# A change to a kernel

A Trainium2 kernel in Tile for eight cores. Each change is traced through the code before it is run; then its result is given, and at the end why.

## The inputs

From the reference program:

~~~python
kernel_name = 'mk_recurrent_d1_jaxref_r2_4894c2'
_drawn_inputs = setup_float32
def setup_float32(seed: int=0):
    np.random.seed(seed)
    _w = jnp.asarray
    def _L0_attn_setup():
        import jax, jax.numpy as jnp
        import numpy as np
        LN_EPS = 1e-05
        key = jax.random.key(0)
        ks = jax.random.split(key, 5)
        B, S, E, H = (4, 512, 512, 16)
        sd = E ** (-0.5)
        return {'x': jax.random.normal(ks[0], (B, S, E), jnp.float32), 'Wq': jax.random.normal(ks[1], (E, E), jnp.float32) * sd, 'Wk': jax.random.normal(ks[2], (E, E), jnp.float32) * sd, 'Wv': jax.random.normal(ks[3], (E, E), jnp.float32) * sd, 'bias_table': jax.random.normal(ks[4], (2 * S - 1, H), jnp.float32) * 0.02, 'ln_gamma': jnp.ones((E,), jnp.float32), 'ln_beta': jnp.zeros((E,), jnp.float32)}
    _L0_attn_in = _L0_attn_setup()
    def _L0_ffn_setup():
        import jax, jax.numpy as jnp
        import numpy as np
        import math
        BETA = 0.9
        THRESHOLD = 1.0
        NUM_STEPS = 5
        ALPHA = 2.0
        @jax.custom_vjp
        def spike_fn(u):
            return (u > 0).astype(u.dtype)
        def _spike_fwd(u):
            return (spike_fn(u), u)
        def _spike_bwd(u, g):
            s = jnp.pi / 2.0 * ALPHA * u
            return (g * (ALPHA / 2.0) / (1.0 + s * s),)
        spike_fn.defvjp(_spike_fwd, _spike_bwd)
        key = jax.random.key(0)
        k1, k2, k3 = jax.random.split(key, 3)
        n_embd = 512
        x = jax.random.normal(k1, (4, 1024, n_embd), dtype=jnp.float32)
        W_fc = jax.random.normal(k2, (4 * n_embd, n_embd), dtype=jnp.float32) / math.sqrt(n_embd)
        W_proj = jax.random.normal(k3, (n_embd, 4 * n_embd), dtype=jnp.float32) / math.sqrt(4 * n_embd)
        return {'x': x, 'W_fc': W_fc, 'W_proj': W_proj}
    _L0_ffn_in = _L0_ffn_setup()
    _d = {'L0_attn_x': _L0_attn_in['x'], 'L0_attn_Wq': _L0_attn_in['Wq'], 'L0_attn_Wk': _L0_attn_in['Wk'], 'L0_attn_Wv': _L0_attn_in['Wv'], 'L0_attn_bias_table': _L0_attn_in['bias_table'], 'L0_attn_ln_gamma': _L0_attn_in['ln_gamma'], 'L0_attn_ln_beta': _L0_attn_in['ln_beta'], 'L0_ffn_W_fc': _L0_ffn_in['W_fc'], 'L0_ffn_W_proj': _L0_ffn_in['W_proj']}
    _x0 = _d['L0_attn_x']
    _d['L0_attn_x'] = jax.random.normal(jax.random.fold_in(jax.random.key(0), 1), (8, 1024, 512), dtype=_x0.dtype)
    del _x0
    return _d
def setup_float32(seed=0):
    import zlib
    import numpy as np
    out = dict(_drawn_inputs(seed))
    spreads = {'L0_attn_ln_gamma': (1.0, 0.2), 'L0_attn_ln_beta': (0.0, 0.1)}
    factors = {'L0_attn_Wq': 6.036, 'L0_attn_Wk': 5.863}
    for name, (base, spread) in spreads.items():
        noise = np.random.default_rng([zlib.crc32(name.encode()), seed]).standard_normal(out[name].shape)
        drawn = base * np.exp(spread * noise) if base else spread * noise
        out[name] = jnp.asarray(drawn.astype(out[name].dtype))
    for name, factor in factors.items():
        out[name] = (out[name] * factor).astype(out[name].dtype)
    return out
def setup_inputs():
    return {k: jnp.asarray(v).astype(jnp.bfloat16) for k, v in setup_float32(0).items()}
~~~

## The kernel

This version passes the check below.

~~~python
import contextlib
import numpy as np
import concourse.bass as bass
import concourse.tile as tile
from concourse import mybir
from concourse.masks import make_identity
BF = mybir.dt.bfloat16
F32 = mybir.dt.float32
I32 = mybir.dt.int32
U16 = mybir.dt.uint16
AF = mybir.ActivationFunctionType
ALU = mybir.AluOpType
PSUM = bass.MemoryType.PSUM
DRAM = bass.MemoryType.DRAM
S, E, H, D, F = 1024, 512, 16, 32, 2048
NB, EK, FT = 8, 4, 16
SCALE = E ** -0.5
LN_EPS = 1e-5
SHIFT = 4.0
SUM_LO, SUM_HI = 1e-30, 1e30
XW = 1152
TABW = 1280
MESH = ("core_a", "core_b", "hbm")
def input_shard_spec():
    return {
        "L0_attn_x": (MESH, None, None),
        "L0_attn_Wq": (("core_a", "core_b"), "hbm"),
        "L0_attn_Wk": (("core_a", "core_b"), "hbm"),
        "L0_attn_Wv": (("core_a", "core_b"), "hbm"),
        "L0_ffn_W_fc": (MESH, None),
        "L0_ffn_W_proj": (None, MESH),
    }
def _spike_count(y):
    mem = np.float32(0.0)
    count = 0
    for _ in range(5):
        reset = np.float32(1.0) if mem - np.float32(1.0) > 0 else np.float32(0.0)
        mem = np.float32(np.float32(np.float32(0.9) * mem) + y) - reset
        count += int(mem - np.float32(1.0) > 0)
    return count
def _spike_thresholds():
    found = []
    for k in range(1, 6):
        lo, hi = np.float32(0.0), np.float32(2.0)
        while np.nextafter(lo, hi) < hi:
            mid = np.float32((lo + hi) / np.float32(2.0))
            if _spike_count(mid) >= k:
                hi = mid
            else:
                lo = mid
        found.append(float(lo))
    return found
def kernel(tc, ins, outs):
    nc = tc.nc
    out = outs[0]
    x_in = ins["L0_attn_x"]
    groups = [list(range(8))]
    thresholds = _spike_thresholds()
    levels = [(k / 5.0) / (1.0 + np.exp(-k / 5.0)) for k in range(1, 6)]
    with contextlib.ExitStack() as stack:
        pool = lambda name, bufs, **kw: stack.enter_context(tc.tile_pool(name=name, bufs=bufs, **kw))
        const = pool("const", 1)
        small = pool("small", 8)
        work = pool("work", 2)
        ppool = pool("p", 26)
        xtoep = pool("xtoep", 2)
        gat = pool("gat", 2)
        dram = pool("dram", 1, space=DRAM)
        sc_pool = pool("sc", 3, space=PSUM)
        misc_pool = pool("misc", 2, space=PSUM)
        def misc(shape, dt=F32):
            return misc_pool.tile(shape, dt, name="misc", tag="misc")
        x_sb = const.tile([128, NB, E], BF, name="x_sb")
        wsh = ppool.tile([128, 3, 256], BF, name="wsh", tag="p")
        for i, nm in enumerate("kqv"):
            nc.scalar.dma_start(out=wsh[:, i, :], in_=ins["L0_attn_W" + nm][:, :])
        for t in range(NB):
            nc.sync.dma_start(out=x_sb[:, t, :], in_=x_in[0, t * 128:(t + 1) * 128, :])
        tab = work.tile([128, 8, H], BF, name="tab", tag="tab", bufs=1)
        rows = 2 * 512 - 1
        nc.scalar.dma_start(out=tab[:, 0:7, :], in_=ins["L0_attn_bias_table"][0:896, :].rearrange("(a p) h -> p a h", p=128))
        nc.scalar.dma_start(out=tab[0:127, 7, :], in_=ins["L0_attn_bias_table"][896:rows, :])
        fsh = ppool.tile([128, 2, 512], BF, name="fsh", tag="p")
        nc.scalar.dma_start(out=fsh[:], in_=ins["L0_ffn_W_fc"][:, :].rearrange("(i p) c -> p i c", p=128))
        psh = ppool.tile([128, 4, 256], BF, name="psh", tag="p")
        nc.scalar.dma_start(out=psh[:], in_=ins["L0_ffn_W_proj"][:, :].rearrange("(a p) c -> p a c", p=128))
        gamma = const.tile([128, E], BF, name="gamma")
        beta = const.tile([128, E], BF, name="beta")
        for t, nm in ((gamma, "gamma"), (beta, "beta")):
            nc.scalar.dma_start(out=t[:], in_=ins["L0_attn_ln_" + nm][:].unsqueeze(0).broadcast_to([128, E]))
        ident = const.tile([128, 128], BF, name="ident")
        make_identity(nc, ident[:])
        flip = const.tile([128, 128], BF, name="flip")
        nc.vector.tensor_copy(flip[:], ident[:, ::-1])
        negone = const.tile([128, 128], BF, name="negone")
        nc.vector.memset(negone[:], -1.0 / D)
        blk = const.tile([128, 128], BF, name="blk")
        nc.vector.memset(blk[:], 0.0)
        for j in range(4):
            nc.vector.memset(blk[32 * j:32 * j + 32, 32 * j:32 * j + 32], 1.0)
        nexpo = const.tile([128, 1], F32, name="nexpo")
        nc.gpsimd.memset(nexpo[:], -0.5)
        onecol = const.tile([128, 1], BF, name="onecol")
        nc.vector.memset(onecol[:], 1.0)
        def gather(dst, src):
            with tc.collective(replica_groups=groups, shared_outs=[dst[:]], sems=1) as cc:
                (recv,) = cc.sems
                inc = cc.remote_dma_broadcast_einops(dst[:], src, remote_sem=recv, repeat="R p f -> S p R f")
                cc.wait_inc(recv, inc, acquire=[dst[:]])
        wq_all = gat.tile([128, 8, 768], BF, name="wq_all", tag="big")
        wmine = ppool.tile([128, 3, 2, 128], BF, name="wmine", tag="p")
        ps = misc([128, 3, 2, 128], BF)
        for i in range(3):
            for j in range(2):
                nc.tensor.transpose(ps[:, i, j, :], wsh[:, i, j * 128:(j + 1) * 128], ident[:])
        nc.vector.tensor_copy(wmine[:], ps[:])
        gather(wq_all, wmine[:].rearrange("p i j c -> p (i j c)"))
        wview = wq_all[:].rearrange("p (a b) (i j c) -> p a b i j c", b=2, i=3, j=2)
        def wqkv(nm, g, e):
            return wview[:, g, e // 2, "kqv".index(nm), e % 2, :]
        xnT = const.tile([128, EK, S], BF, name="xnT")
        xnR = [ppool.tile([128, 2, 512], BF, name="xnR", tag="p") for _ in range(EK)]
        def norm_stats(src):
            st = small.tile([128, 6], F32, name="st", tag="st")
            nc.vector.bn_stats(st[:], src)
            mv = small.tile([128, 2], F32, name="mv", tag="mv")
            nc.vector.bn_aggr(mv[:], st[:])
            rstd = small.tile([128, 1], F32, name="rstd", tag="rstd")
            nc.gpsimd.tensor_scalar(rstd[:], mv[:, 1:2], LN_EPS, None, op0=ALU.add)
            nc.gpsimd.tensor_tensor(rstd[:], rstd[:], nexpo[:], op=ALU.pow)
            return mv, rstd
        for t in range(NB):
            mv, rstd = norm_stats(x_sb[:, t, :])
            xn = work.tile([128, E], BF, name="xn", tag="xn")
            nc.vector.tensor_scalar(xn[:], x_sb[:, t, :], mv[:, 0:1], rstd[:], op0=ALU.subtract, op1=ALU.mult)
            ps = sc_pool.tile([128, EK, 128], F32, name="xr", tag="sc")
            for e in range(EK):
                nc.tensor.matmul(ps[:, e, :], xn[:, e * 128:(e + 1) * 128], flip[:], start=e == 0, stop=e == EK - 1)
            for e in range(EK):
                nc.scalar.copy(xnR[e][:, t // 4, (t % 4) * 128:(t % 4 + 1) * 128], ps[:, e, :])
            ps = misc([128, EK, 128], BF)
            for e in range(EK):
                nc.tensor.transpose(ps[:, e, :], xn[:, e * 128:(e + 1) * 128], ident[:])
            nc.scalar.copy(xnT[:, :, t * 128:(t + 1) * 128], ps[:])
        kT = const.tile([128, 4, S], BF, name="kT")
        qT = const.tile([128, 4, S], BF, name="qT")
        kvar = const.tile([128, 4], F32, name="kvar")
        SH = {}
        def proj_k(g):
            yield 2.1
            for c in range(2):
                ps = misc([128, 512])
                for e in range(EK):
                    nc.tensor.matmul(ps[:], wqkv("k", g, e), xnR[e][:, c, :], start=e == 0, stop=e == EK - 1)
                nc.vector.tensor_copy(kT[:, g, c * 512:(c + 1) * 512], ps[:])
            junk = ppool.tile([128, S], BF, name="ksq", tag="p")
            ss = small.tile([128, 1], F32, name="ss", tag="ss")
            nc.vector.scalar_tensor_tensor(junk[:], kT[:, g, :], 1.0, kT[:, g, :], op0=ALU.mult, op1=ALU.mult, accum_out=ss[:])
            ssb = small.tile([128, 1], BF, name="ssb", tag="ssb")
            nc.vector.tensor_copy(ssb[:], ss[:])
            yield 0.1
            ps = misc([128, 1])
            nc.tensor.matmul(ps[:], blk[:], ssb[:], start=True, stop=True)
            nc.vector.tensor_scalar(kvar[:, g:g + 1], ps[:], SHIFT * SHIFT / (D * S), None, op0=ALU.mult)
        def proj_q(g, hf):
            yield 1.05
            cols = slice(hf * 512, hf * 512 + 512)
            ps = misc([128, 512])
            for e in range(EK):
                nc.tensor.matmul(ps[:], wqkv("q", g, e), xnT[:, e, cols], start=e == 0, stop=e == EK - 1)
            nc.vector.tensor_copy(qT[:, g, cols], ps[:])
            qsq = work.tile([128, 512], BF, name="qsq", tag="qsq")
            nc.vector.tensor_tensor(qsq[:], qT[:, g, cols], qT[:, g, cols], op=ALU.mult)
            yield 0.27
            ps2 = misc([128, 512])
            nc.tensor.matmul(ps2[:], blk[:], qsq[:], start=True, stop=True)
            sh = work.tile([128, 512], U16, name="shift", tag="shift", bufs=5)
            SH[(g, hf)] = sh[:].bitcast(BF)
            msq = work.tile([128, 512], BF, name="msq", tag="msq", bufs=1)
            nc.vector.tensor_scalar(msq[:], ps2[:], kvar[:, g:g + 1], None, op0=ALU.mult)
            half = work.tile([128, 512], U16, name="half", tag="half", bufs=1)
            nc.vector.tensor_scalar(half[:], msq[:].bitcast(U16), 1, None, op0=ALU.logical_shift_right)
            nc.vector.tensor_scalar(sh[:], half[:], float(0x1FBD), None, op0=ALU.add)
        V1 = const.tile([128, NB, H, 34], BF, name="V1")
        nc.gpsimd.memset(V1[:, :, :, 32:33], 1.0)
        def proj_v(tb):
            yield 1.05
            ps = misc([128, 512])
            for e in range(EK):
                nc.tensor.matmul(ps[:].rearrange("p (a c) -> p a c", a=4), xnR[e][:, tb // 4, (tb % 4) * 128:(tb % 4 + 1) * 128],
                                 wview[:, :, e // 2, 2, e % 2, :], start=e == 0, stop=e == EK - 1)
            nc.vector.tensor_copy(V1[:, tb, :, 0:32], ps[:].rearrange("p (h d) -> p h d", d=32))
        VP = []
        def prefix_v():
            yield 0.0
            Vp = gat.tile([128, NB - 1, E], BF, name="Vp", tag="big")
            VP.append(Vp)
            acc = ppool.tile([128, E], F32, name="vacc", tag="p")
            for i in range(7):
                v = V1[:, i, :, 0:32]
                av = acc[:].rearrange("p (h d) -> p h d", d=32)
                if i == 0:
                    nc.gpsimd.tensor_copy(av, v)
                else:
                    nc.gpsimd.tensor_tensor(av, av, v, op=ALU.add)
                nc.gpsimd.tensor_copy(Vp[:, i, :], acc[:])
        tabd = dram.tile([H, TABW], BF, name="tabd")
        def table():
            ps = misc([128, 8, 128], BF)
            for a in range(8):
                n = 128 if a < 7 else 127
                nc.tensor.transpose(ps[0:H, a, 0:n], tab[0:n, a, :], ident[0:n, 0:n])
            tabT = work.tile([H, TABW], BF, name="tabT", tag="tabT", bufs=1)
            flat = ps[0:H].rearrange("p a c -> p (a c)")
            nc.vector.tensor_copy(tabT[:, 0:rows], flat[:, 0:rows])
            nc.vector.tensor_copy(tabT[:, rows:TABW], flat[:, rows - 1:rows].broadcast_to([H, TABW - rows]))
            nc.sync.dma_start(out=tabd[:], in_=tabT[:])
        wfcT = const.tile([128, 8, EK * 256], BF, name="wfcT")
        wpT = const.tile([128, 8, 2 * E], BF, name="wpT")
        def share_fc():
            mine = ppool.tile([128, EK, 2, 128], BF, name="fmine", tag="p")
            for i in range(2):
                ps = misc([128, EK, 128], BF)
                for e in range(EK):
                    nc.tensor.transpose(ps[:, e, :], fsh[:, i, e * 128:(e + 1) * 128], ident[:])
                nc.vector.tensor_copy(mine[:, :, i, :], ps[:])
            gather(wfcT, mine[:].rearrange("p e i c -> p (e i c)"))
        def share_proj():
            mine = ppool.tile([128, 2, 4, 128], BF, name="pmine", tag="p")
            for i in range(2):
                ps = misc([128, 4, 128], BF)
                for a in range(4):
                    nc.tensor.transpose(ps[:, a, :], psh[:, a, i * 128:(i + 1) * 128], ident[:])
                nc.vector.tensor_copy(mine[:, i, :, :], ps[:])
            gather(wpT, mine[:].rearrange("p i a c -> p (i a c)"))
        o_bias = const.tile([128, NB, E], BF, name="o_bias")
        o_sb = const.tile([128, NB, E], BF, name="o_sb")
        started = set()
        def half_heads(t, pr, hf):
            return t[:, hf * 4:hf * 4 + 4, pr * 64:pr * 64 + 64]
        def bias_pair(pr):
            ps = None
            for jj in range(2):
                h = pr * 2 + jj
                xt = xtoep.tile([128, XW], BF, name="xt", tag="xt")
                src = bass.AP(tabd.tensor, tabd.offset + h * TABW, [[1, 128], [1, XW]])
                nc.sync.dma_start(out=xt[:], in_=src)
                yield 0.9
                if jj == 0:
                    ps = misc([128, NB, 2, 32])
                for dd in range(0, -8, -1):
                    nb = NB + dd
                    nc.tensor.matmul(ps[:, 0:nb, jj, :], xt[:, (dd + 7) * 128:(dd + 8) * 128], V1[:, -dd:NB, h, 0:32],
                                     start=dd == 0, stop=False)
                nc.tensor.matmul(ps[:, 1:NB, jj, :], xt[:, 1024:1152], VP[0][:, :, h * 32:h * 32 + 32], start=False, stop=True)
            nc.vector.tensor_copy(o_bias[:, :, pr * 64:pr * 64 + 64], ps[:].rearrange("p s j d -> p s (j d)"))
            started.add(pr)
            for hf in range(2):
                if (pr, hf) in started:
                    ov = half_heads(o_sb, pr, hf)
                    nc.gpsimd.tensor_tensor(ov, ov, half_heads(o_bias, pr, hf), op=ALU.add)
        P = {}
        def burst(u, tb):
            hf, g = divmod(u, 4)
            pp = [ppool.tile([128, 2, 512], BF, name="p", tag="p") for _ in range(2)]
            P[(u, tb)] = pp
            sc = [sc_pool.tile([128, 2, 512], F32, name="sc", tag="sc") for _ in range(2)]
            for j in range(4):
                r = slice(32 * j, 32 * j + 32)
                nc.tensor.matmul(sc[j // 2][:, j % 2, :], kT[r, g, tb * 128:(tb + 1) * 128], qT[r, g, hf * 512:hf * 512 + 512],
                                 start=True, stop=False, tile_position=(32 * j, 0))
            for j in range(4):
                r = slice(32 * j, 32 * j + 32)
                nc.tensor.matmul(sc[j // 2][:, j % 2, :], negone[r, :], SH[(g, hf)][r, :],
                                 start=False, stop=True, tile_position=(32 * j, 0))
            for i in range(2):
                nc.scalar.activation(pp[i][:], sc[i][:], AF.Exp, scale=SCALE)
        rsum = const.tile([128, 2, H, 4], F32, name="rsum")
        def pv(u, i):
            hf, g = divmod(u, 4)
            pr = g * 2 + i
            ps = None
            for jj in range(2):
                yield 0.85
                if jj == 0:
                    ps = misc([128, 2, 4, 33])
                for sb in range(4):
                    for tb in range(NB):
                        nc.tensor.matmul(ps[:, jj, sb, :], P[(u, tb)][i][:, jj, sb * 128:(sb + 1) * 128], V1[:, tb, 2 * pr + jj, 0:33],
                                         start=tb == 0, stop=tb == NB - 1)
            rs = rsum[:, hf, 2 * pr:2 * pr + 2, :]
            nc.vector.tensor_copy(rs, ps[:, :, :, 32])
            rcp = small.tile([128, 2, 4], F32, name="rcp", tag="rcp")
            nc.vector.reciprocal(rcp[:], rs)
            rb = rcp[:].unsqueeze(3).broadcast_to([128, 2, 4, 32])
            ov = half_heads(o_sb, pr, hf).rearrange("p s (j d) -> p j s d", j=2)
            if pr in started:
                bv = half_heads(o_bias, pr, hf).rearrange("p s (j d) -> p j s d", j=2)
                tmp = work.tile([128, 2, 4, 32], F32, name="tmp", tag="tmp")
                nc.vector.tensor_tensor(tmp[:], ps[:, :, :, 0:32], rb, op=ALU.mult)
                nc.gpsimd.tensor_tensor(ov, bv, tmp[:], op=ALU.add)
            else:
                nc.vector.tensor_tensor(ov, ps[:, :, :, 0:32], rb, op=ALU.mult)
            started.add((pr, hf))
        hT = {}
        def fc(hf, ft, late=False):
            yield 1.05
            if ft % 2 == 0:
                hT[(hf, ft // 2)] = ppool.tile([128, 2, 512], BF, name="hT", tag="p")
            ps = misc([128, 512])
            for e in range(EK):
                nc.tensor.matmul(ps[:], wfcT[:, ft // 2, e * 256 + (ft % 2) * 128:e * 256 + (ft % 2) * 128 + 128],
                                 xnT[:, e, hf * 512:hf * 512 + 512], start=e == 0, stop=e == EK - 1)
            u = work.tile([128, 512], BF, name="u", tag="u")
            dst = hT[(hf, ft // 2)][:, ft % 2, :]
            if late:
                nc.scalar.activation(u[:], ps[:], AF.Relu)
                eng = nc.vector if ft % 2 else nc.gpsimd
                eng.tensor_tensor(dst, u[:], u[:], op=ALU.mult)
            else:
                nc.vector.tensor_scalar(u[:], ps[:], 0.0, None, op0=ALU.max)
                nc.gpsimd.tensor_tensor(dst, u[:], u[:], op=ALU.mult)
        G = {}
        def proj(hf, tt):
            ps = misc([128, 512])
            for ft in range(FT):
                nc.tensor.matmul(ps[:], hT[(hf, ft // 2)][:, ft % 2, tt * 128:(tt + 1) * 128],
                                 wpT[:, ft // 2, (ft % 2) * E:(ft % 2 + 1) * E], start=ft == 0, stop=ft == FT - 1)
            y = ppool.tile([128, 512], F32, name="y", tag="p")
            nc.scalar.copy(y[:], ps[:])
            gt = work.tile([128, E], BF, name="g", tag="g", bufs=4)
            G[hf * 4 + tt] = gt
            nc.vector.tensor_scalar(gt[:], y[:], thresholds[0], float(levels[0]), op0=ALU.is_gt, op1=ALU.mult)
            for k in range(1, 5):
                lv = work.tile([128, 512], BF, name="lv", tag="lv")
                nc.vector.tensor_scalar(lv[:], y[:], thresholds[k], float(levels[k]), op0=ALU.is_gt, op1=ALU.mult)
                nc.vector.tensor_tensor(gt[:], gt[:], lv[:], op=ALU.max)
        def normed(sb):
            mv, rstd = norm_stats(o_sb[:, sb, :])
            z = work.tile([128, E], BF, name="z", tag="z", bufs=3)
            nc.vector.tensor_scalar(z[:], o_sb[:, sb, :], mv[:, 0:1], rstd[:], op0=ALU.subtract, op1=ALU.mult)
            nc.vector.tensor_tensor(z[:], z[:], gamma[:], op=ALU.mult)
            nc.vector.tensor_tensor(z[:], z[:], beta[:], op=ALU.add)
            return z
        def finish(sb, z):
            fin = gat.tile([128, E], BF, name="fin", tag="fin")
            every = gat.tile([128, 8, E], BF, name="every", tag="big")
            nc.vector.tensor_tensor(z[:], z[:], G[sb][:], op=ALU.mult)
            nc.vector.tensor_tensor(fin[:], z[:], x_sb[:, sb, :], op=ALU.add)
            gather(every, fin[:])
            nc.sync.dma_start(out=out[:, sb * 128:(sb + 1) * 128, :].rearrange("r p e -> p r e"), in_=every[:])
        def check_sums():
            ok = work.tile([128, 128], F32, name="ok", tag="ok", bufs=1)
            rs = rsum[:].rearrange("p a h s -> p (a h s)")
            nc.vector.tensor_scalar(ok[:], rs, SUM_LO, None, op0=ALU.is_ge)
            nc.vector.scalar_tensor_tensor(ok[:], rs, SUM_HI, ok[:], op0=ALU.is_le, op1=ALU.mult)
            low = small.tile([128, 1], BF, name="low", tag="low", bufs=1)
            nc.vector.tensor_reduce(low[:], ok[:], axis=mybir.AxisListType.X, op=ALU.min)
            ps = misc([1, 1])
            nc.tensor.matmul(ps[:], low[:], onecol[:], start=True, stop=True)
            flag = small.tile([1, 1], I32, name="flag", tag="flag", bufs=1)
            nc.vector.tensor_copy(flag[:], ps[:])
            return flag
        def true_max_attention():
            with tc.For_i(0, NB, 1) as sb:
                qs = work.tile([128, 4, 128], BF, name="qs", tag="qsq")
                nc.vector.tensor_copy(qs[:], qT[:, :, bass.ds(sb * 128, 128)])
                slots = [ppool.tile([128, 2, 512], BF, name="slow_p", tag="p") for _ in range(4)]
                for h in range(H):
                    g, j = divmod(h, 4)
                    r = slice(32 * j, 32 * j + 32)
                    sc = sc_pool.tile([128, 2, 512], F32, name="sc", tag="sc")
                    for c in range(2):
                        nc.tensor.matmul(sc[:, c, :], qs[r, g, :], kT[r, g, c * 512:(c + 1) * 512],
                                         start=True, stop=True, tile_position=(32 * j, 0))
                    mx = small.tile([128, 1], F32, name="mx", tag="mx")
                    nc.vector.tensor_reduce(mx[:], sc[:].rearrange("p a c -> p (a c)"), axis=mybir.AxisListType.X, op=ALU.max)
                    nc.vector.tensor_scalar(mx[:], mx[:], -SCALE, None, op0=ALU.mult)
                    p, pT = slots[h % 2], slots[2 + h % 2]
                    nc.scalar.activation(p[:], sc[:], AF.Exp, scale=SCALE, bias=mx[:])
                    for c in range(2):
                        ps = misc([128, 4, 128], BF)
                        for i in range(4):
                            nc.tensor.transpose(ps[:, i, :], p[:, c, i * 128:(i + 1) * 128], ident[:])
                        nc.vector.tensor_copy(pT[:, c, :], ps[:].rearrange("p i c -> p (i c)"))
                    ps = misc([128, 33])
                    for tb in range(NB):
                        nc.tensor.matmul(ps[:], pT[:, tb // 4, (tb % 4) * 128:(tb % 4 + 1) * 128], V1[:, tb, h, 0:33],
                                         start=tb == 0, stop=tb == NB - 1)
                    rc = small.tile([128, 1], F32, name="rc", tag="rc")
                    nc.vector.reciprocal(rc[:], ps[:, 32:33])
                    sl = (slice(None), bass.ds(sb, 1), slice(h * 32, h * 32 + 32))
                    nc.vector.scalar_tensor_tensor(o_sb[sl].rearrange("p s d -> p (s d)"), ps[:, 0:32], rc[:],
                                                   o_bias[sl].rearrange("p s d -> p (s d)"), op0=ALU.mult, op1=ALU.add)
        from collections import deque
        def run(gen):
            for _ in gen:
                pass
        class Filler:
            def __init__(self):
                self.items = deque()
                self.cost = None
                self.gen = None
            def add(self, gen, front=False):
                (self.items.appendleft if front else self.items.append)(gen)
            def spend(self, credit):
                while True:
                    if self.gen is None:
                        if not self.items:
                            return 0.0
                        self.gen = self.items.popleft()
                        self.cost = next(self.gen, None)
                    if self.cost is not None and credit < self.cost * 0.6:
                        return credit
                    if self.cost is not None:
                        credit -= self.cost
                        self.cost = next(self.gen, None)
                    if self.cost is None:
                        self.gen = None
        def weave(*gens):
            live = list(gens)
            pending = [next(g, None) for g in live]
            while any(p is not None for p in pending):
                for i, g in enumerate(live):
                    if pending[i] is not None:
                        yield pending[i]
                        pending[i] = next(g, None)
        table()
        share_fc()
        share_proj()
        order = tc.manual_schedule(engines={mybir.EngineType.PE})
        order.__enter__()
        run(weave(proj_k(0), proj_q(0, 0), proj_v(0), proj_v(1), proj_v(2)))
        fill = Filler()
        for tb in range(3, NB):
            fill.add(proj_v(tb))
        fill.add(weave(proj_k(1), proj_q(1, 0)))
        fill.add(prefix_v())
        fill.add(weave(proj_k(2), proj_q(2, 0)))
        fill.add(weave(proj_k(3), proj_q(3, 0), fc(0, 0), fc(0, 1)))
        def seq(*gens):
            for g in gens:
                yield from g
        for pr in range(8):
            fill.add(bias_pair(pr))
            if pr % 2 == 0:
                fill.add(weave(proj_q(pr // 2, 1), seq(fc(0, 2 + pr), fc(0, 3 + pr))))
        for ft in range(10, FT):
            fill.add(fc(0, ft))
        credit = 0.0
        for u in range(8):
            for tb in range(NB):
                burst(u, tb)
                if tb == 0:
                    attn = seq(pv(u - 1, 0), pv(u - 1, 1)) if u else iter(())
                    left = next(attn, None)
                    steps = 2
                else:
                    steps = 1
                credit += 1.3
                while left is not None and steps:
                    credit -= left
                    left = next(attn, None)
                    steps -= 1
                credit = fill.spend(credit)
        fill.spend(1e9)
        run(pv(7, 0))
        run(pv(7, 1))
        flag = check_sums()
        proj(0, 0)
        order.__exit__(None, None, None)
        good = nc.values_load(flag[0:1, 0:1], min_val=0, max_val=128)
        with tc.If(good < 128):
            true_max_attention()
        z = normed(0)
        for sb in range(NB):
            if sb:
                z = normed(sb)
                if sb == 4:
                    for ft in range(FT):
                        run(fc(1, ft, late=True))
                proj(sb // 4, sb % 4)
            finish(sb, z)
~~~

## The check

Each version is built for the chip and then run in the instruction-level simulator with its race detector on. The run must end, and the outputs must be finite and agree with the reference within bounds. A version can fail by a data race, a semaphore race, a deadlock, NaN or inf, wrong values, a read of memory that it has not written, or a refusal by the build. The simulator fills memory that was never written with NaN and refuses most reads of bytes that still belong to an earlier tile. Tile gives a tile its slot at its first write; tiles of one tag take their slots in the order in which the code first writes them, while other ready work may be reordered; a deadlock over slots is found when the kernel is built.

## Change 1, to the kernel above

~~~diff
--- before.py
+++ after.py
@@ -1,4 +1,5 @@
 import contextlib
+from collections import deque
 import numpy as np
 import concourse.bass as bass
 import concourse.tile as tile
@@ -74,32 +75,33 @@
         wsh = ppool.tile([128, 3, 256], BF, name="wsh", tag="p")
         for i, nm in enumerate("kqv"):
             nc.scalar.dma_start(out=wsh[:, i, :], in_=ins["L0_attn_W" + nm][:, :])
-        for t in range(NB):
-            nc.sync.dma_start(out=x_sb[:, t, :], in_=x_in[0, t * 128:(t + 1) * 128, :])
+        for t in range(0, NB, 2):
+            nc.sync.dma_start(out=x_sb[:, t:t + 2, :], in_=x_in[0, t * 128:(t + 2) * 128, :].rearrange("(a p) c -> p a c", p=128))
         tab = work.tile([128, 8, H], BF, name="tab", tag="tab", bufs=1)
         rows = 2 * 512 - 1
-        nc.scalar.dma_start(out=tab[:, 0:7, :], in_=ins["L0_attn_bias_table"][0:896, :].rearrange("(a p) h -> p a h", p=128))
-        nc.scalar.dma_start(out=tab[0:127, 7, :], in_=ins["L0_attn_bias_table"][896:rows, :])
+        nc.sync.dma_start(out=tab[:, 0:7, :], in_=ins["L0_attn_bias_table"][0:896, :].rearrange("(a p) h -> p a h", p=128))
+        nc.sync.dma_start(out=tab[0:127, 7, :], in_=ins["L0_attn_bias_table"][896:rows, :])
         fsh = ppool.tile([128, 2, 512], BF, name="fsh", tag="p")
-        nc.scalar.dma_start(out=fsh[:], in_=ins["L0_ffn_W_fc"][:, :].rearrange("(i p) c -> p i c", p=128))
+        nc.sync.dma_start(out=fsh[:], in_=ins["L0_ffn_W_fc"][:, :].rearrange("(i p) c -> p i c", p=128))
         psh = ppool.tile([128, 4, 256], BF, name="psh", tag="p")
-        nc.scalar.dma_start(out=psh[:], in_=ins["L0_ffn_W_proj"][:, :].rearrange("(a p) c -> p a c", p=128))
+        nc.sync.dma_start(out=psh[:], in_=ins["L0_ffn_W_proj"][:, :].rearrange("(a p) c -> p a c", p=128))
         gamma = const.tile([128, E], BF, name="gamma")
         beta = const.tile([128, E], BF, name="beta")
         for t, nm in ((gamma, "gamma"), (beta, "beta")):
-            nc.scalar.dma_start(out=t[:], in_=ins["L0_attn_ln_" + nm][:].unsqueeze(0).broadcast_to([128, E]))
+            nc.sync.dma_start(out=t[:], in_=ins["L0_attn_ln_" + nm][:].unsqueeze(0).broadcast_to([128, E]))
+        head = tc.manual_schedule(engines={mybir.EngineType.PE, mybir.EngineType.DVE, mybir.EngineType.Pool, mybir.EngineType.Activation})
+        head.__enter__()
         ident = const.tile([128, 128], BF, name="ident")
         make_identity(nc, ident[:])
+        nexpo = const.tile([128, 1], F32, name="nexpo")
+        nc.gpsimd.memset(nexpo[:], -0.5)
         flip = const.tile([128, 128], BF, name="flip")
-        nc.vector.tensor_copy(flip[:], ident[:, ::-1])
         negone = const.tile([128, 128], BF, name="negone")
         nc.vector.memset(negone[:], -1.0 / D)
         blk = const.tile([128, 128], BF, name="blk")
         nc.vector.memset(blk[:], 0.0)
         for j in range(4):
             nc.vector.memset(blk[32 * j:32 * j + 32, 32 * j:32 * j + 32], 1.0)
-        nexpo = const.tile([128, 1], F32, name="nexpo")
-        nc.gpsimd.memset(nexpo[:], -0.5)
         onecol = const.tile([128, 1], BF, name="onecol")
         nc.vector.memset(onecol[:], 1.0)
         def gather(dst, src):
@@ -113,45 +115,54 @@
         for i in range(3):
             for j in range(2):
                 nc.tensor.transpose(ps[:, i, j, :], wsh[:, i, j * 128:(j + 1) * 128], ident[:])
-        nc.vector.tensor_copy(wmine[:], ps[:])
+        nc.scalar.copy(wmine[:], ps[:])
         gather(wq_all, wmine[:].rearrange("p i j c -> p (i j c)"))
         wview = wq_all[:].rearrange("p (a b) (i j c) -> p a b i j c", b=2, i=3, j=2)
         def wqkv(nm, g, e):
             return wview[:, g, e // 2, "kqv".index(nm), e % 2, :]
         xnT = const.tile([128, EK, S], BF, name="xnT")
-        xnR = [ppool.tile([128, 2, 512], BF, name="xnR", tag="p") for _ in range(EK)]
+        o_bias = const.tile([128, NB, E], BF, name="o_bias")
+        xnR = o_bias[:].rearrange("p (e a) c -> p e (a c)", e=EK)
         def norm_stats(src):
             st = small.tile([128, 6], F32, name="st", tag="st")
             nc.vector.bn_stats(st[:], src)
             mv = small.tile([128, 2], F32, name="mv", tag="mv")
             nc.vector.bn_aggr(mv[:], st[:])
             rstd = small.tile([128, 1], F32, name="rstd", tag="rstd")
-            nc.gpsimd.tensor_scalar(rstd[:], mv[:, 1:2], LN_EPS, None, op0=ALU.add)
+            nc.vector.tensor_scalar(rstd[:], mv[:, 1:2], LN_EPS, None, op0=ALU.add)
             nc.gpsimd.tensor_tensor(rstd[:], rstd[:], nexpo[:], op=ALU.pow)
             return mv, rstd
-        for t in range(NB):
-            mv, rstd = norm_stats(x_sb[:, t, :])
+        def norm_in(t, mv, rstd):
             xn = work.tile([128, E], BF, name="xn", tag="xn")
             nc.vector.tensor_scalar(xn[:], x_sb[:, t, :], mv[:, 0:1], rstd[:], op0=ALU.subtract, op1=ALU.mult)
+            cols = slice(t * 128, t * 128 + 128)
             ps = sc_pool.tile([128, EK, 128], F32, name="xr", tag="sc")
             for e in range(EK):
                 nc.tensor.matmul(ps[:, e, :], xn[:, e * 128:(e + 1) * 128], flip[:], start=e == 0, stop=e == EK - 1)
-            for e in range(EK):
-                nc.scalar.copy(xnR[e][:, t // 4, (t % 4) * 128:(t % 4 + 1) * 128], ps[:, e, :])
+            nc.scalar.copy(xnR[:, :, cols], ps[:])
             ps = misc([128, EK, 128], BF)
             for e in range(EK):
                 nc.tensor.transpose(ps[:, e, :], xn[:, e * 128:(e + 1) * 128], ident[:])
-            nc.scalar.copy(xnT[:, :, t * 128:(t + 1) * 128], ps[:])
+            nc.scalar.copy(xnT[:, :, cols], ps[:])
+        stats = [norm_stats(x_sb[:, 0, :])]
+        nc.vector.tensor_copy(flip[:], ident[:, ::-1])
+        for t in range(1, NB):
+            stats.append(norm_stats(x_sb[:, t, :]))
+            norm_in(t - 1, *stats[t - 1])
+        norm_in(NB - 1, *stats[NB - 1])
+        head.__exit__(None, None, None)
+        order = tc.manual_schedule(engines={mybir.EngineType.PE})
+        order.__enter__()
         kT = const.tile([128, 4, S], BF, name="kT")
         qT = const.tile([128, 4, S], BF, name="qT")
         kvar = const.tile([128, 4], F32, name="kvar")
         SH = {}
         def proj_k(g):
-            yield 2.1
             for c in range(2):
+                yield 1.05
                 ps = misc([128, 512])
                 for e in range(EK):
-                    nc.tensor.matmul(ps[:], wqkv("k", g, e), xnR[e][:, c, :], start=e == 0, stop=e == EK - 1)
+                    nc.tensor.matmul(ps[:], wqkv("k", g, e), xnR[:, e, c * 512:(c + 1) * 512], start=e == 0, stop=e == EK - 1)
                 nc.vector.tensor_copy(kT[:, g, c * 512:(c + 1) * 512], ps[:])
             junk = ppool.tile([128, S], BF, name="ksq", tag="p")
             ss = small.tile([128, 1], F32, name="ss", tag="ss")
@@ -187,7 +198,7 @@
             yield 1.05
             ps = misc([128, 512])
             for e in range(EK):
-                nc.tensor.matmul(ps[:].rearrange("p (a c) -> p a c", a=4), xnR[e][:, tb // 4, (tb % 4) * 128:(tb % 4 + 1) * 128],
+                nc.tensor.matmul(ps[:].rearrange("p (a c) -> p a c", a=4), xnR[:, e, tb * 128:(tb + 1) * 128],
                                  wview[:, :, e // 2, 2, e % 2, :], start=e == 0, stop=e == EK - 1)
             nc.vector.tensor_copy(V1[:, tb, :, 0:32], ps[:].rearrange("p (h d) -> p h d", d=32))
         VP = []
@@ -233,7 +244,6 @@
                     nc.tensor.transpose(ps[:, a, :], psh[:, a, i * 128:(i + 1) * 128], ident[:])
                 nc.vector.tensor_copy(mine[:, i, :, :], ps[:])
             gather(wpT, mine[:].rearrange("p i a c -> p (i a c)"))
-        o_bias = const.tile([128, NB, E], BF, name="o_bias")
         o_sb = const.tile([128, NB, E], BF, name="o_sb")
         started = set()
         def half_heads(t, pr, hf):
@@ -322,72 +332,83 @@
                 nc.gpsimd.tensor_tensor(dst, u[:], u[:], op=ALU.mult)
         G = {}
         def proj(hf, tt):
-            ps = misc([128, 512])
+            ps = None
             for ft in range(FT):
+                if ft % 4 == 0:
+                    yield 1.05
+                if ps is None:
+                    ps = misc([128, 512])
                 nc.tensor.matmul(ps[:], hT[(hf, ft // 2)][:, ft % 2, tt * 128:(tt + 1) * 128],
                                  wpT[:, ft // 2, (ft % 2) * E:(ft % 2 + 1) * E], start=ft == 0, stop=ft == FT - 1)
             y = ppool.tile([128, 512], F32, name="y", tag="p")
             nc.scalar.copy(y[:], ps[:])
-            gt = work.tile([128, E], BF, name="g", tag="g", bufs=4)
+            gt = work.tile([128, E], BF, name="g", tag="g", bufs=3)
             G[hf * 4 + tt] = gt
             nc.vector.tensor_scalar(gt[:], y[:], thresholds[0], float(levels[0]), op0=ALU.is_gt, op1=ALU.mult)
             for k in range(1, 5):
                 lv = work.tile([128, 512], BF, name="lv", tag="lv")
                 nc.vector.tensor_scalar(lv[:], y[:], thresholds[k], float(levels[k]), op0=ALU.is_gt, op1=ALU.mult)
                 nc.vector.tensor_tensor(gt[:], gt[:], lv[:], op=ALU.max)
-        def normed(sb):
+            if hf == 0:
+                finish(tt)
+        def finish(sb):
             mv, rstd = norm_stats(o_sb[:, sb, :])
-            z = work.tile([128, E], BF, name="z", tag="z", bufs=3)
+            z = work.tile([128, E], BF, name="z", tag="z")
             nc.vector.tensor_scalar(z[:], o_sb[:, sb, :], mv[:, 0:1], rstd[:], op0=ALU.subtract, op1=ALU.mult)
             nc.vector.tensor_tensor(z[:], z[:], gamma[:], op=ALU.mult)
             nc.vector.tensor_tensor(z[:], z[:], beta[:], op=ALU.add)
-            return z
-        def finish(sb, z):
             fin = gat.tile([128, E], BF, name="fin", tag="fin")
             every = gat.tile([128, 8, E], BF, name="every", tag="big")
             nc.vector.tensor_tensor(z[:], z[:], G[sb][:], op=ALU.mult)
             nc.vector.tensor_tensor(fin[:], z[:], x_sb[:, sb, :], op=ALU.add)
             gather(every, fin[:])
             nc.sync.dma_start(out=out[:, sb * 128:(sb + 1) * 128, :].rearrange("r p e -> p r e"), in_=every[:])
-        def check_sums():
-            ok = work.tile([128, 128], F32, name="ok", tag="ok", bufs=1)
-            rs = rsum[:].rearrange("p a h s -> p (a h s)")
+        def check_sums(hf):
+            ok = work.tile([128, 64], F32, name="ok", tag="ok", bufs=1)
+            rs = rsum[:, hf].rearrange("p h s -> p (h s)")
             nc.vector.tensor_scalar(ok[:], rs, SUM_LO, None, op0=ALU.is_ge)
             nc.vector.scalar_tensor_tensor(ok[:], rs, SUM_HI, ok[:], op0=ALU.is_le, op1=ALU.mult)
             low = small.tile([128, 1], BF, name="low", tag="low", bufs=1)
             nc.vector.tensor_reduce(low[:], ok[:], axis=mybir.AxisListType.X, op=ALU.min)
+            return low
+        def read_check(low):
             ps = misc([1, 1])
             nc.tensor.matmul(ps[:], low[:], onecol[:], start=True, stop=True)
-            flag = small.tile([1, 1], I32, name="flag", tag="flag", bufs=1)
+            flag = small.tile([1, 1], I32, name="flag", tag="flag", bufs=2)
             nc.vector.tensor_copy(flag[:], ps[:])
             return flag
-        def true_max_attention():
-            with tc.For_i(0, NB, 1) as sb:
-                qs = work.tile([128, 4, 128], BF, name="qs", tag="qsq")
-                nc.vector.tensor_copy(qs[:], qT[:, :, bass.ds(sb * 128, 128)])
-                slots = [ppool.tile([128, 2, 512], BF, name="slow_p", tag="p") for _ in range(4)]
+        def fall_back(flag, hf):
+            good = nc.values_load(flag[0:1, 0:1], min_val=0, max_val=128)
+            with tc.If(good < 128, preferred_fallthrough_block=False):
+                true_max_attention(hf)
+        def true_max_attention(hf):
+            with tc.For_i(hf * 4, hf * 4 + 4, 1) as sb:
+                slow = gat.tile([128, 3, 1024], BF, name="slow", tag="big")
+                qs = slow[:, 2, 0:512].rearrange("p (g c) -> p g c", g=4)
+                p, pT = (slow[:, i, :].rearrange("p (a c) -> p a c", a=2) for i in range(2))
+                sc = sc_pool.tile([128, 2, 512], F32, name="sc", tag="sc")
+                ps_slow = misc([128, 4, 128], BF)
+                acc_slow = misc([128, 33])
+                nc.vector.tensor_copy(qs, qT[:, :, bass.ds(sb * 128, 128)])
                 for h in range(H):
                     g, j = divmod(h, 4)
                     r = slice(32 * j, 32 * j + 32)
-                    sc = sc_pool.tile([128, 2, 512], F32, name="sc", tag="sc")
                     for c in range(2):
                         nc.tensor.matmul(sc[:, c, :], qs[r, g, :], kT[r, g, c * 512:(c + 1) * 512],
                                          start=True, stop=True, tile_position=(32 * j, 0))
-                    mx = small.tile([128, 1], F32, name="mx", tag="mx")
+                    mx = small.tile([128, 1], F32, name="mx", tag="mx", bufs=1)
                     nc.vector.tensor_reduce(mx[:], sc[:].rearrange("p a c -> p (a c)"), axis=mybir.AxisListType.X, op=ALU.max)
                     nc.vector.tensor_scalar(mx[:], mx[:], -SCALE, None, op0=ALU.mult)
-                    p, pT = slots[h % 2], slots[2 + h % 2]
-                    nc.scalar.activation(p[:], sc[:], AF.Exp, scale=SCALE, bias=mx[:])
+                    nc.scalar.activation(p, sc[:], AF.Exp, scale=SCALE, bias=mx[:])
                     for c in range(2):
-                        ps = misc([128, 4, 128], BF)
                         for i in range(4):
-                            nc.tensor.transpose(ps[:, i, :], p[:, c, i * 128:(i + 1) * 128], ident[:])
-                        nc.vector.tensor_copy(pT[:, c, :], ps[:].rearrange("p i c -> p (i c)"))
-                    ps = misc([128, 33])
+                            nc.tensor.transpose(ps_slow[:, i, :], p[:, c, i * 128:(i + 1) * 128], ident[:])
+                        nc.vector.tensor_copy(pT[:, c, :], ps_slow[:].rearrange("p i c -> p (i c)"))
+                    ps = acc_slow
                     for tb in range(NB):
                         nc.tensor.matmul(ps[:], pT[:, tb // 4, (tb % 4) * 128:(tb % 4 + 1) * 128], V1[:, tb, h, 0:33],
                                          start=tb == 0, stop=tb == NB - 1)
-                    rc = small.tile([128, 1], F32, name="rc", tag="rc")
+                    rc = small.tile([128, 1], F32, name="rc", tag="rc", bufs=1)
                     nc.vector.reciprocal(rc[:], ps[:, 32:33])
                     sl = (slice(None), bass.ds(sb, 1), slice(h * 32, h * 32 + 32))
                     nc.vector.scalar_tensor_tensor(o_sb[sl].rearrange("p s d -> p (s d)"), ps[:, 0:32], rc[:],
@@ -425,28 +446,75 @@
                     if pending[i] is not None:
                         yield pending[i]
                         pending[i] = next(g, None)
+        def run(gen):
+            for _ in gen:
+                pass
+        class Filler:
+            def __init__(self):
+                self.items = deque()
+                self.cost = None
+                self.gen = None
+            def add(self, gen, front=False):
+                (self.items.appendleft if front else self.items.append)(gen)
+            def spend(self, credit):
+                while True:
+                    if self.gen is None:
+                        if not self.items:
+                            return 0.0
+                        self.gen = self.items.popleft()
+                        self.cost = next(self.gen, None)
+                    if self.cost is not None and credit < self.cost * 0.6:
+                        return credit
+                    if self.cost is not None:
+                        credit -= self.cost
+                        self.cost = next(self.gen, None)
+                    if self.cost is None:
+                        self.gen = None
+        def weave(*gens):
+            live = list(gens)
+            pending = [next(g, None) for g in live]
+            while any(p is not None for p in pending):
+                for i, g in enumerate(live):
+                    if pending[i] is not None:
+                        yield pending[i]
+                        pending[i] = next(g, None)
+        def seq(*gens):
+            for g in gens:
+                yield from g
+        def step(gen, n=1):
+            for _ in range(n):
+                next(gen, None)
+        k0, q0 = proj_k(0), proj_q(0, 0)
+        step(k0)
+        step(q0)
+        step(k0)
+        step(q0)
+        run(proj_v(0))
+        step(k0)
+        run(proj_v(1))
+        run(k0)
+        run(proj_v(2))
+        run(q0)
         table()
         share_fc()
         share_proj()
-        order = tc.manual_schedule(engines={mybir.EngineType.PE})
-        order.__enter__()
-        run(weave(proj_k(0), proj_q(0, 0), proj_v(0), proj_v(1), proj_v(2)))
         fill = Filler()
         for tb in range(3, NB):
             fill.add(proj_v(tb))
         fill.add(weave(proj_k(1), proj_q(1, 0)))
         fill.add(prefix_v())
         fill.add(weave(proj_k(2), proj_q(2, 0)))
-        fill.add(weave(proj_k(3), proj_q(3, 0), fc(0, 0), fc(0, 1)))
-        def seq(*gens):
-            for g in gens:
-                yield from g
+        fill.add(weave(proj_k(3), proj_q(3, 0)))
+        for g in range(0, 4, 2):
+            fill.add(weave(proj_q(g, 1), proj_q(g + 1, 1)))
         for pr in range(8):
             fill.add(bias_pair(pr))
-            if pr % 2 == 0:
-                fill.add(weave(proj_q(pr // 2, 1), seq(fc(0, 2 + pr), fc(0, 3 + pr))))
-        for ft in range(10, FT):
-            fill.add(fc(0, ft))
+            fill.add(fc(0, 2 * pr))
+            fill.add(fc(0, 2 * pr + 1))
+        for tt in range(4):
+            fill.add(proj(0, tt))
+        for ft in range(FT):
+            fill.add(fc(1, ft))
         credit = 0.0
         for u in range(8):
             for tb in range(NB):
@@ -457,27 +525,28 @@
                     steps = 2
                 else:
                     steps = 1
-                credit += 1.3
+                credit += 1.83
                 while left is not None and steps:
                     credit -= left
                     left = next(attn, None)
                     steps -= 1
+                if u == 4 and tb == 2:
+                    low = check_sums(0)
+                if u == 4 and tb == 3:
+                    flag = read_check(low)
                 credit = fill.spend(credit)
+                if u == 4 and tb == 4:
+                    assert all(pr in started for pr in range(8))
+                    fall_back(flag, 0)
         fill.spend(1e9)
         run(pv(7, 0))
         run(pv(7, 1))
-        flag = check_sums()
-        proj(0, 0)
+        low = check_sums(1)
+        run(proj(1, 0))
+        flag = read_check(low)
+        fall_back(flag, 1)
+        for tt in range(4):
+            if tt:
+                run(proj(1, tt))
+            finish(4 + tt)
         order.__exit__(None, None, None)
-        good = nc.values_load(flag[0:1, 0:1], min_val=0, max_val=128)
-        with tc.If(good < 128):
-            true_max_attention()
-        z = normed(0)
-        for sb in range(NB):
-            if sb:
-                z = normed(sb)
-                if sb == 4:
-                    for ft in range(FT):
-                        run(fc(1, ft, late=True))
-                proj(sb // 4, sb % 4)
-            finish(sb, z)
~~~

### Trace

1. The diff, in order.
- Loads: x in four two-block DMAs; tab, fsh, psh, gamma and beta move from `nc.scalar` to `nc.sync`.
- `head` pins PE, DVE, Pool and Activation; `flip` and `nexpo` move; `wmine` is copied by ScalarE.
- `xnR` becomes a view of `o_bias` instead of four "p" tiles; the eps add moves to DVE; normalisation is software-pipelined.
- `proj_k` yields 1.05 twice; `proj` becomes a generator holding one "misc" tile over three of its four yields; "g" goes to 3 slots, "z" to 2.
- `finish` absorbs `normed`; the sum check is split per half; the slow path takes "big", one "sc" and two "misc" tiles.
- The fill queue is reordered and extended with proj(0,·) and fc(1,·); credit is 1.83; `fall_back(flag, 0)` sits at u=4, tb=4.

2. Loads. `x_sb[:, t:t + 2, :]` is [128,2,512], and the source `(a p) c -> p a c` with 256 rows gives the same shape. t = 0, 2, 4, 6 covers all eight blocks. Only the issuing queue changes for the others; no cast or transpose is involved, so SP is legal for them.

3. Head order. Does anything read before its writer? `make_identity` precedes the six transposes. `flip` is written after the first stats and before `norm_in(0)`. `nexpo` is set before the first pow. On DVE, stats(t) precede norm_in(t-1), whose `xn` waits for Pool's pow of t-1, which was issued earlier. For t=7, "mv" and "rstd" have 8 slots with at most two pairs live. The copy `nc.scalar.copy(xnR[:, :, cols], ps[:])` is [128,4,128] on both sides, PSUM to SBUF, legal on ScalarE. "xr" takes one sc slot and is freed by that copy.

4. The `xnR` alias. `o_bias` is [128,8,512]; `p (e a) c -> p e (a c)` gives [128,4,1024], matching `e*1024 + column`. Who overwrites it? `bias_pair` does, with `nc.vector.tensor_copy(o_bias[...], ps[...])`. The last readers are proj_v(7) and proj_k(3). Both stand ahead of bias_pair(0) in the FIFO queue, and both accesses go through one tile, so Tile's history orders them. This alias holds.

5. "shift" has 5 slots. In code order: (0,0) (1,0) (2,0) (3,0) (0,1) fill them. (1,1) needs (0,0), last read by burst(0,7). (2,1) needs (1,0), last read by burst(1,7), yet its write can be emitted during u=1. Does PE stall? The matmul into `ps2` is freed by `msq`; `msq` is freed by `half`; only `half` and `sh` wait. For (3,1), `msq` can still be written, so its `ps2` is freed too. DVE is no longer pinned after `head.__exit__`, so later DVE work may pass. PE reaches burst(1,7), and the slot comes free.

6. "p", 26 slots. With all eight hT(0,·) tiles live plus 16 P tiles of the previous unit, burst(u,0) takes the last 2. At tb=0 the two pv steps finish pv(u-1,0), and eight P tiles come free. `y` is written after that. fc(1,·) follows proj(0,3), the last reader of the first hT set. The count fits.

7. Credit to the assert. Bursts up to u=4, tb=4: 4*8 + 5 = 37, giving 37*1.83 = 67.71. pv costs 4*0.85 = 3.4 for each of u=1..4, and u=4's four steps are paid at tb=0 (two), 1 and 2: 13.6 in all. Net for the filler: 54.11.

Queue costs:
- proj_v(3..7): 5.25
- three weaves of proj_k (1.05+1.05+0.1) and proj_q (1.05+0.27): 10.56
- prefix_v: 0.0
- four proj_q(·,1): 5.28, sum 21.09
- eight bias_pairs at 1.8 and sixteen fc at 1.05: 31.2, sum 52.29

bias_pair(7) ends at 50.19, so `assert all(pr in started ...)` is met. `check_sums(0)` at tb=2 comes after pv(3,1) has ended, because the attn loop runs before it.

8. Does finish(0) run before the fallback? proj(0,0) needs 4*1.05, to 56.49; the largest overspend is 0.42, reaching 54.53. So it has not finished. Then how far is it? After tb=3 the net is 36*1.83 - 13.6 = 52.28. The pending fc(0,15) sees credit 1.04, above 0.63, and is paid, leaving -0.01. proj(0,0) is primed at its first yield, with no PSUM yet. At tb=4 credit is 1.82: the first 1.05 is paid, `ps = misc([128, 512])` is made, and ft 0..3 run. Credit 0.77 is above 0.63, so ft 4..7 run as well. Credit is -0.28 and `spend` returns. Then `fall_back(flag, 0)` follows in code.

9. "misc" slots at that point. `misc_pool = pool("misc", 2, space=PSUM)`: two slots. proj(0,0)'s `ps` has been first written by eight matmuls, and ft 8..15 and `nc.scalar.copy(y[:], ps[:])` still come after the If. One slot is held. Inside the If, `ps_slow = misc([128, 4, 128], BF)` is first written by the transposes of h=0 and last read at h=15. `acc_slow = misc([128, 33])` is first written by the pv matmuls of h=0 and used until h=15. The two are live together, so three slots are needed of two. Could the held one be released first? PE is under `order`, so ft 8 cannot be pulled ahead of the If, and work outside an If is not interleaved with work inside it. `read_check`'s [1,1] tile is already freed by its DVE copy and does not matter. Could more banks exist? sc takes 3 x 2 banks and misc 2: all eight PSUM banks of 2 KiB that the Trainium skill states.

10. Correction margin for step 8: even without the second payment the first alone claims the slot, and 1.82 against 0.63 is not a rounding matter. The If's body is scheduled whether or not it is taken at run time.

11. Remaining places. Slow "big" tile: wq_all's last reader is proj_q(3,1) and Vp's is bias_pair(7), both past, so slots exist. `slow` is 3*1024 elements, below wq_all's 6144. The second `fall_back(flag, 1)` follows a completed proj(1,0), so both misc slots are free there. "g" with 3 slots: each proj(0,tt) finishes its own block, and the second half does one finish after each proj. `preferred_fallthrough_block` is a builder argument whose effect is not printed; nothing rests on it.

12. Weighing. The alias, shift and "p" questions close on their lines. The slot demand in the first fallback does not: `acc_slow` waits for proj(0,0)'s `ps`, whose release lies behind the If on PE. It is fixed by the credit arithmetic on every schedule, and is met at build time. The forecast is a slot deadlock found by the build.

Verdict before the run: it deadlocks (chance of passing: 8 in 100).

### Result

The version deadlocked.

~~~text
concourse.bass_interp.DeadlockException: Deadlock detected!
Tile misc_2132 (needed by I-2117, BassTileConditionalBlock from kernel.py::382) is waiting for a slot of tag 'misc' (without tag= or offset=, a tile's tag is its name) of pool 'misc' (bufs=2); only 1 of that tag's slots is held (by misc_2094), but this control-flow block can't start until as many are free as its body uses.
If the tiles on a line above must be live at the same time, raise bufs= for their tag or give some of them another tag.
Core 0, ins I-2571, InstMatmult from kernel.py::280 deadlocked waiting for instruction I-2117, BassTileConditionalBlock from kernel.py::382 to start in instruction I-2571
Core 0, ins I-2571, InstMatmult from kernel.py::280 deadlocked waiting for instruction I-2135, InstMatmult from kernel.py::397 to start in instruction I-2571
Core 0, ins I-2572, InstMatmult from kernel.py::280 deadlocked waiting for instruction I-2135, InstMatmult from kernel.py::397 to start in instruction I-2572
Core 0, ins I-2572, InstMatmult from kernel.py::280 deadlocked waiting for instruction I-2571, InstMatmult from kernel.py::280 to start in instruction I-2572
Core 0, ins I-2573, InstMatmult from kernel.py::280 deadlocked waiting for instruction I-2572, InstMatmult from kernel.py::280 to start in instruction I-2573
Core 0, ins I-2575, InstMatmult from kernel.py::284 deadlocked waiting for instruction I-2574, InstMatmult from kernel.py::280 to start in instruction I-2575
Core 0, ins I-2575, InstMatmult from kernel.py::284 deadlocked waiting for instruction I-2572, InstMatmult from /op
~~~

## Trying a fix

Steps 8 and 9 found this: the held `misc_2094` is the `ps` of `proj(0, 0)`, `misc_2132` is a tile of the If's body, and I-2117 is the conditional block. The repair can place `fall_back(flag, 0)` where no half-done generator holds "misc", as after the filler's spend at tb=3.

~~~diff
--- before.py
+++ after.py
@@ -536,5 +536,5 @@
                     flag = read_check(low)
                 credit = fill.spend(credit)
-                if u == 4 and tb == 4:
+                if u == 4 and tb == 3:
                     assert all(pr in started for pr in range(8))
                     fall_back(flag, 0)
~~~

Entering `spend` at u=4, tb=3, the filler has 2.09: fc(0,14) and fc(0,15) are paid, leaving -0.01, and proj(0,0) is only primed, without PSUM. bias_pair(7) is finished and `read_check` precedes the call, so the assert holds and both "misc" slots come free. The margin rests on fixed costs. The second fallback also follows a completed proj. What remains is a fault in the collectives or the race check that the deadlock hid. Chance of passing: 77 in 100.

The patched version read memory that it had not written, or went out of bounds.

~~~text
concourse.bass_interp.WorkerFailure: Worker process crashed during simulation: 1 (exit code 1), 2 (exit code 1), 3 (exit code 1), 4 (exit code 1), 5 (exit code 1), 6 (exit code 1), 7 (exit code 1), 8 (exit code 1)
Worker 1 raised RuntimeError: Attempt to read data for sbuf tensor kvar_351 (id: 57) accessed memory that's uninitialized
(The other workers' errors are in this exception's `raised`, and on stderr.)
~~~

### A second try, on top of the first

The deadlock is gone; the build finishes and a second fault, hidden before, shows. The message names `kvar`, whose column g is written at the end of `proj_k(g)` and read for `msq` at the end of `proj_q(g, 0)`. The change split `yield 2.1` into two yields of 1.05, so `proj_k` has three yields against two in `proj_q`. In `weave`, round one runs k's first half and the q projection. Round two runs k's second half, then q's `msq` line. Only round three writes `kvar`. Thus g=1, 2 and 3 read an unwritten column; g=0 is safe, since `run(k0)` precedes `run(q0)`. The repair can hold each q one round back. A leading 0.0 yield does so, keeping both the split and the queue costs.

~~~diff
--- before.py
+++ after.py
@@ -502,8 +502,8 @@
         for tb in range(3, NB):
             fill.add(proj_v(tb))
-        fill.add(weave(proj_k(1), proj_q(1, 0)))
+        fill.add(weave(proj_k(1), seq(iter((0.0,)), proj_q(1, 0))))
         fill.add(prefix_v())
-        fill.add(weave(proj_k(2), proj_q(2, 0)))
-        fill.add(weave(proj_k(3), proj_q(3, 0)))
+        fill.add(weave(proj_k(2), seq(iter((0.0,)), proj_q(2, 0))))
+        fill.add(weave(proj_k(3), seq(iter((0.0,)), proj_q(3, 0))))
         for g in range(0, 4, 2):
             fill.add(weave(proj_q(g, 1), proj_q(g + 1, 1)))
~~~

Round three now runs k's `kvar` write first and q's `msq` read second, for all three groups. The added cost is zero, so fc(0,15) still ends at u=4, tb=3, and the first fallback keeps its clean "misc" slots. Every shift tile is still written before its bursts, and neither generator holds PSUM over a yield. The second halves of q come later and need only `kvar`. A race or a wrong value, reached only now in the simulation, is the remaining risk. Chance of passing: 84 in 100.

The patched version passed the check.

The runs confirm both mends in turn: the first let the build finish, the second let the check pass; the patched version was not run on a chip. It cures the faults and keeps the split of `proj_k`. It gives up running the first fallback one burst later, and the earlier round of q beside k. Running `proj_k(g)` wholly before `proj_q(g, 0)` would also serve. The first forecast's "What remains" missed `kvar`.

## Why change 1 failed

For the first fault the deciding rule comes from the message: this conditional block can't start until as many "misc" slots are free as its body uses. In the kernel before the change, the If came after a whole `proj(0, 0)`, when no "misc" tile was open.

For the second, a generator runs its code only when it is resumed, so the yields fix the order in which the reader and the writer of a tile are emitted. Tile can order a read behind a write that came earlier in code, but not behind one that comes later. Before the change, `yield 2.1` let `proj_k` reach its last part in round two, ahead of `proj_q` in that same round.

On a chip. The build stops while the instructions are being ordered, so no program exists and nothing reaches a chip.

The trace in hindsight. Steps 8 and 9 decided the first failure: the credit count, and two body tiles beside one half-finished `ps`. The recount agrees.

The trace missed a second fault, in the order of `kvar`. Step 1 lists that `proj_k` yields 1.05 twice, but no step redoes the rounds of `weave` with it. The build stopped earlier, so only the run after the first try showed it.

To carry over. When a conditional block moves between the yields of interleaved generators, add the slots held by tiles still open there to the slots that the block's body uses, and compare the sum with each tag's slots. When a yield is added to, taken from or moved in a woven generator, redo the rounds and check that every shared value is written before its partner reads it.
